# A change to a kernel

A Trainium2 kernel in raw Bass. Each change is traced through the code before it is run; then its result is given, and at the end why.

## The inputs

The reference program's inputs, by name, type and shape:

~~~text
L0_attn_hidden_states: float32 [16, 512, 128]
L0_attn_c_attn_w: float32 [128, 384]
L0_attn_c_attn_b: float32 [384]
L0_attn_c_proj_w: float32 [128, 128]
L0_attn_c_proj_b: float32 [128]
L0_ffn_k0: bool [256, 512]
L0_ffn_k1: bool [512, 512]
L0_ffn_k2: bool [512, 128]
L0_ffn_s0: float32 []
L0_ffn_s1: float32 []
L0_ffn_s2: float32 []
~~~

## The kernel

This version passes the check below. Parts that the changes do not touch are left out, as marked.

~~~python
from contextlib import ExitStack
import concourse.bass as bass
from concourse import mybir
F32 = mybir.dt.float32
F32R = mybir.dt.float32r
BF16 = mybir.dt.bfloat16
ALU = mybir.AluOpType
ACT = mybir.ActivationFunctionType
AX = mybir.AxisListType
HEADS = 16
FOCUS = 1.6
EPS = 1e-5
NEG = -3.0e38
PLACES = (
    ("ffn1_0", -2, (0, 4), (0, 4)),
    ("ffn1_1", -2, (0, 4), (0, 4)),
    ("ffn1_2", -2, (0, 6), (0, 6)),
    ("v", 1, (0, 7), (0, 8)),
    ("ffn1_3", -2, (0, 9), (0, 9)),
    ("xT", 2, (0, 9), (0, 9)),
    ("tok_0", -1, (1, 1), (1, 1)),
    ("tok_1", -1, (1, 2), (1, 2)),
    ("tok_2", -1, (1, 2), (1, 3)),
    ("negmax1", 0, (1, 3), (1, 4)),
    ("tok_3", -1, (1, 5), (1, 5)),
    ("q", 2, (1, 5), (1, 5)),
    ("k", 2, (1, 6), (1, 6)),
    ("ffn2T", -2, (1, 8), (2, 0)),
    ("ffn2", -2, (2, 2), (2, 3)),
    ("attnT", -1, (2, 3), (2, 3)),
    ("proj", -1, (2, 6), (2, 6)),
    ("x1T", -1, (3, 2), (3, 2)),
    ("negmax0", 1, (3, 3), (3, 4)),
# ... lines 34 to 36 left out
    ("ffn0_3", -1, (3, 9), (3, 9)),
)
BANK_USES = tuple((what, batch) for what, batch, _, _ in PLACES)
FFN2_STEPS = ((1, 8), (1, 8), (1, 9), (1, 9))
HIGH_STEPS = {"ffn1_0": (0, 4), "ffn1_1": (0, 5), "ffn1_2": (0, 7), "ffn1_3": (1, 3),
              "x1T": (3, 3), "ffn0_0": (3, 5), "ffn0_1": (3, 6), "ffn0_2": (3, 9), "ffn0_3": (3, 9)}
MIDDLE_STEP = (2, 2)
NEGMAX_SPLIT = (((3, 0), (3, 0), (3, 1), (3, 2)), ((1, 0), (1, 0), (1, 1), (1, 2)))
NEGMAX_ROWS = ((3, 5), (1, 5))
LN_VAR = ((2, 7), (2, 3))
LN_OUT = (((3, 0), (3, 0), (3, 0), (3, 0)), ((2, 7), (2, 7), (2, 7), (2, 7)))
SUM_STEPS = (1, 3, 5, 7)
SUMS_OUT = 9
UNROLL = 2
class At:
    def __init__(self, c, reg=None):
        self.c, self.reg = c, reg
    def __add__(self, k):
        return At(self.c + k, self.reg)
    def times(self, per, plus=0):
        k = self.c * per + plus
        return k if self.reg is None else self.reg * (UNROLL * per) + k
    @property
    def parity(self):
        return self.c % 2
def block_kernel(nc, x, w_qkv, b_qkv, w_proj, b_proj, k0, k1, k2, s0, s1, s2, out):
    B, S, D = x.shape
    H, R = HEADS, D // HEADS
    P = 128
    T = S // P
    F = k0.shape[1]
    FT = F // P
    SCALE = float(R) ** -0.5
    G = 4
    STEPS = 10
    HALF = H // 2
    MAX_RING = 3
    QK_ROWS, MAX_ROW = 72, 72
    ALL_ROWS = MAX_ROW + 3
    FIRST, LAST = -2, B + 1
    LOOP = (3, B - 3)
    assert (D, H, T, FT, R) == (128, 16, 4, 4, 8) and (LOOP[1] - LOOP[0]) % UNROLL == 0
    def live(b):
        return b.reg is not None or 0 <= b.c < B
    USES = len(BANK_USES)
# ... lines 82 to 85 left out
    def use(n, what):
        before = [d for w, d in BANK_USES[:[w for w, _ in BANK_USES].index(what)]]
        if n.reg is None:
            i = used_before[n.c] + sum(0 <= n.c + d < B for d in before)
            return i % 2, i // 2 + 1
        i = used_before[LOOP[0]] + USES * (n.c - LOOP[0]) + len(before)
        return i % 2, n.reg * (UNROLL * USES // 2) + (i // 2 + 1)
    def use_of(b, what):
        return use(b + -dict(BANK_USES)[what], what)
    with ExitStack() as ctx:
        def sb(name, shape, dt=F32):
            return ctx.enter_context(nc.sbuf_tensor(name, shape, dt))
        def sem(name):
            return ctx.enter_context(nc.semaphore(name))
        score_ps = ctx.enter_context(nc.psum_tensor("score_ps", [P, 2, S], F32))
        max_ps = ctx.enter_context(nc.psum_tensor("max_ps", [P, MAX_RING, S], F32))
        av_ps = ctx.enter_context(nc.psum_tensor("av_ps", [P, S], F32))
        bank_ps = ctx.enter_context(nc.psum_tensor("bank_ps", [P, 2, S], F32))
# ... lines 104 to 107 left out
        minus_half = sb("minus_half", [P, T])
        one = sb("one", [1, P])
        exp_one = sb("exp_one", [1, 1])
        wc = sb("wc", [P, 3 * D])
        wqk = sb("wqk", [P, 2, P])
        wp = sb("wp", [P, D])
        ones_bf = sb("ones_bf", [3, S], BF16)
        bqk = sb("bqk", [P, 2])
        bv = sb("bv", [P, D])
        bp = sb("bp", [P, D])
        scales = sb("scales", [P, 3])
        scales2 = sb("scales2", [P, 3])
        w0 = sb("w0", [P, F], F32R)
        w1 = sb("w1", [P, FT, F], F32R)
        w2 = sb("w2", [P, FT, D], F32R)
        stack = [sb(f"stack{i}", [P, H, 2, S], BF16) for i in range(2)]
        x_in = sb("x_in", [P, T, D])
        x_res = sb("x_res", [P, T, D])
        xT = sb("xT", [P, S])
        qk = sb("qk", [P, 2, S])
        parts = sb("parts", [P, 6, S], BF16)
        vaug = [sb(f"vaug{i}", [P, T, H, R + 1]) for i in range(2)]
        negmax = sb("negmax", [P, 2, T, HALF])
        negmax_rest = sb("negmax_rest", [P, 2, T, HALF])
        negmax_parts = sb("negmax_parts", [P, 2, T, 3, HALF], BF16)
        negmaxT = sb("negmaxT", [3 * HALF, 2, S], BF16)
        e = [sb(f"e{i}", [P, STEPS, S]) for i in range(2)]
        avT = sb("avT", [P, G, S])
        recip = sb("recip", [P, 2, H])
        attn = sb("attn", [P, T, D])
        attnT = sb("attnT", [P, S])
        res1 = sb("res1", [P, T, D])
        x1 = sb("x1", [P, T, D])
        stats = sb("stats", [P, 2, T, 6])
        moments = sb("moments", [P, 2, T, 2])
        var_eps = sb("var_eps", [P, 2, T])
        rstd = sb("rstd", [P, 2, T])
        neg_mean = sb("neg_mean", [P, 2, T])
        shift = sb("shift", [P, 2, T])
# ... lines 147 to 150 left out
        h_lo = [sb(f"h{i}_lo", [P, FT, S], F32R) for i in range(2)]
        res2 = sb("res2", [P, T, D])
        raw0 = e[0][:, 0:2, :].rearrange("p a s -> p (a s)").bitcast(mybir.dt.uint8)[:, 0:2 * F]
        raw1 = e[0][:, 2:4, :].rearrange("p a s -> p (a s)").bitcast(mybir.dt.uint8)[:, 0:FT * F]
        raw2 = e[0][:, 4:5, :].rearrange("p a s -> p (a s)").bitcast(mybir.dt.uint8)[:, 0:FT * D]
        w0_half = e[0][:, 5, :]
        w_loaded = sem("w_loaded")
        ffn_loaded = sem("ffn_loaded")
        consts_step = sem("consts_step")
        consts_ready = sem("consts_ready")
        ones_in = [sem(f"ones{i}_in") for i in range(2)]
        setup_step = sem("setup_step")
        x_loaded = sem("x_loaded")
        xres_loaded = sem("xres_loaded")
        xres_biased = sem("xres_biased")
        bank_full = [sem(f"bank{i}_full") for i in range(2)]
        bank_free = [sem(f"bank{i}_free") for i in range(2)]
        split_step = sem("split_step")
        stacked = [sem(f"stacked{i}") for i in range(2)]
        v_ready = sem("v_ready")
        max_scored = sem("max_scored")
        max_taken = sem("max_taken")
        negmax_step = sem("negmax_step")
        negmax_in = [sem(f"negmax_in{i}") for i in range(2)]
        scored = sem("scored")
# ... lines 176 to 188 left out
        def run(eng, iteration):
            for n in range(FIRST, LOOP[0]):
                iteration(At(n))
            with eng.Fori(0, (LOOP[1] - LOOP[0]) // UNROLL) as i:
                for u in range(UNROLL):
                    iteration(At(LOOP[0] + u, i))
            for n in range(LOOP[1], LAST + 1):
                iteration(At(n))
        def wait_full(eng, u):
            eng.wait_ge(bank_full[u[0]], u[1])
        def wait_free(eng, u):
            eng.wait_ge(bank_free[u[0]], u[1])
        def apart(eng):
            eng.nop(nofuse=True)
        def ahead(n, g):
            return (n, 3) if g == 0 else (n + 1, g + -1)
        def last_batch(b):
            return b.reg is None and b.c == B - 1
        def full_slot(b, k):
            return (b.c * 9 + k) % 2
        @block.sync
        def _(sp):
# ... lines 211 to 226 left out
                         k2.rearrange("(a p) n -> p a n", p=P)).then_inc(ffn_loaded, 16)
            for i, s in enumerate((s0, s1, s2)):
                sp.dma_start(scales[:, i:i + 1], s.partition_broadcast(P)).then_inc(ffn_loaded, 16)
            sp.wait_ge(consts_ready, 1)
            for i in range(2):
                sp.dma_start(stack[i][MAX_ROW:ALL_ROWS, :, 1, :],
                             ones_bf[:].unsqueeze(1).broadcast_to([3, H, S])).then_inc(ones_in[i], 16)
            def stack_half(b, half, levels=(0, 1, 2)):
                for a in range(3):
                    for c in range(3):
                        row = R * (3 * a + c)
                        if max(a, c) in levels:
                            src = parts[64 * half:64 * half + 64, c:3 + a + 1:3 + a - c, :]
                            sp.dma_start(stack[b.parity][row:row + R, HALF * half:HALF * half + HALF, :, :],
                                         src).then_inc(stacked[half], 16)
            def store(b):
                sp.wait_ge(ln_step[1], b.times(4, 4))
                sp.dma_start(out_tok[b.times(1)], res2[:]).then_inc(stored, 16)
            def later_half(n):
                b = n + 1
                if not live(b) or (b.reg is None and b.c == 0):
                    return
                sp.wait_ge(split_step, b.times(3, 3))
                apart(sp)
                if live(n + -1):
                    sp.wait_ge(scored, (n + -1).times(G * STEPS, 4 * STEPS))
                stack_half(b, 1)
            def earlier_half(n):
# ... lines 255 to 257 left out
                if b.reg is None and b.c == 0:
                    wait_free(sp, use_of(b, "q"))
                    wait_free(sp, use_of(b, "k"))
                    stack_half(b, 0, levels=(0,))
                    sp.wait_ge(split_step, 2)
                    stack_half(b, 0, levels=(1,))
                    sp.wait_ge(split_step, 3)
                    stack_half(b, 0, levels=(2,))
                    stack_half(b, 1)
                    return
                sp.wait_ge(split_step, b.times(3, 3))
                apart(sp)
                if live(n):
# ... lines 271 to 288 left out
        def _(pool):
            step = 0
            for t, v in ((ident, 0.0), (ident_bf, 0.0), (future_bf, 0.0), (mult, FOCUS)):
                nc.gpsimd.memset(t[:], v).then_inc(consts_step, 1)
                step += 1
            nc.gpsimd.memset(minus_half[:], -0.5).then_inc(consts_step, 1)
            nc.gpsimd.memset(one[:], 1.0).then_inc(consts_step, 1)
            nc.gpsimd.memset(ones_bf[:], 1.0).then_inc(consts_step, 1)
            step += 3
            pool.wait_ge(consts_step, step)
            for t in (ident, ident_bf):
                nc.gpsimd.affine_select(out=t[:], in_=t[:], compare_op=ALU.not_equal, fill=1.0, base=0,
                                        pattern=[[-1, P]], channel_multiplier=1).then_inc(consts_step, 1)
            nc.gpsimd.affine_select(out=future_bf[:], in_=future_bf[:], compare_op=ALU.is_ge, fill=NEG, base=0,
                                    pattern=[[1, P]], channel_multiplier=-1).then_inc(consts_step, 1)
            first_end = max(1, S // 3)
            second_end = max(first_end + 1, 2 * S // 3)
            step += 3
            for h, base, sign in ((0, first_end - 1, -1), (1, -first_end, 1), (2, -second_end, 1),
                                  (1, second_end - 1, -1)):
                pool.wait_ge(consts_step, step)
                nc.gpsimd.affine_select(out=mult[:, :, h:h + 1], in_=mult[:, :, h:h + 1], compare_op=ALU.is_ge,
                                        fill=1.0, base=base, pattern=[[sign * P, T], [0, 1]],
                                        channel_multiplier=sign).then_inc(consts_step, 1)
                step += 1
            pool.wait_ge(consts_step, step)
            nc.gpsimd.memset(recip[:], 1.0).then_inc(consts_ready, 1)
            pool.wait_ge(consts_ready, 1)
            def split(b, k):
                if k == 0:
                    wait_free(pool, use_of(b, "q"))
                    wait_free(pool, use_of(b, "k"))
                else:
                    pool.wait_ge(split_step, b.times(3, k))
                if k == 0:
                    ins = nc.gpsimd.tensor_tensor(qk[:], qk[:], parts[:, 0:4:3, :], ALU.subtract)
                else:
                    ins = nc.gpsimd.tensor_tensor(parts[:, 2:6:3, :], qk[:], parts[:, 1:5:3, :], ALU.subtract)
                ins.then_inc(split_step, 1)
            def mask(n, g, k):
                buf = e[g % 2]
                if k == 0:
                    after, blocks = 4, (buf[:, 0:4, 0:P],)
                elif k == 1:
                    after, blocks = 8, (buf[:, 4:8, 0:P], buf[:, 4:8, 3 * P:S])
                else:
                    halves = buf[:, 8:10, :].rearrange("p h (a c) -> p (h a) c", c=2 * P)
                    after, blocks = 10, (halves[:, :, 0:P],)
                pool.wait_ge(exped, n.times(G * STEPS, STEPS * g + after))
                apart(pool)
                for ap in blocks:
                    last = nc.gpsimd.affine_select(out=ap, in_=ap, compare_op=ALU.is_ge, fill=0.0, base=0,
                                                   pattern=[[0, 4], [1, P]], channel_multiplier=-1)
                last.then_inc(masked, 1)
            def low_part(b, layer, m):
                k = 1 + FT * layer + m
                pool.wait_ge(hi_ready, b.times(9, k + 1))
                nc.gpsimd.tensor_tensor(h_lo[layer][:, m, :], full[:, full_slot(b, k), :],
                                        h_hi[layer][:, m, :].bitcast(F32), ALU.subtract).then_inc(split_ready, 1)
            def rstd_of(b, i):
                pool.wait_ge(ln_step[i], b.times(4, 3))
                nc.gpsimd.tensor_tensor(rstd[:, i, :], var_eps[:, i, :], minus_half[:],
                                        ALU.pow).then_inc(rstd_ready[i], 1)
                pool.wait_ge(rstd_ready[i], b.times(2, 1))
                nc.gpsimd.tensor_tensor(shift[:, i, :], neg_mean[:, i, :], rstd[:, i, :],
                                        ALU.mult).then_inc(rstd_ready[i], 1)
            def iteration(n):
                def low(layer, m):
                    b = n + (-2 if layer else -1)
                    if live(b) and not last_batch(b):
                        low_part(b, layer, m)
                def bias_residual():
                    b = n + -1
                    if live(b):
                        pool.wait_ge(xres_loaded, b.times(16, 16))
                        nc.gpsimd.tensor_tensor(x_res[:], x_res[:], bp[:].unsqueeze(1).broadcast_to([P, T, D]),
                                                ALU.add).then_inc(xres_biased, 1)
                def split_qk(k):
                    b = n + 2
                    if live(b) and not (b.reg is None and b.c == 0):
                        split(b, k)
                def rstd_of_layer(i):
                    b = n + (-2 if i else -1)
                    if live(b):
                        rstd_of(b, i)
                def masks(g, k):
                    if live(n):
                        mask(n, g, k)
                masks(0, 0)
                low(1, 0)
                low(1, 1)
                masks(0, 1)
                low(1, 2)
                masks(0, 2)
                low(1, 3)
                masks(1, 0)
                bias_residual()
                masks(1, 1)
                split_qk(0)
                masks(1, 2)
                rstd_of_layer(1)
                split_qk(2)
                masks(2, 0)
                rstd_of_layer(0)
                masks(2, 1)
                masks(2, 2)
                masks(3, 0)
                low(0, 0)
# ... lines 397 to 404 left out
        def _(act):
            act.wait_ge(consts_ready, 1)
            nc.scalar.activation(exp_one[:], one[0:1, 0:1], ACT.Exp)
            act.wait_ge(w_loaded, 16 * 8)
            def take(u, out_ap, func, **kw):
                wait_full(act, u)
                nc.scalar.activation(out_ap, bank_ps[:, u[0], :], func, **kw).then_inc(bank_free[u[0]], 1)
            def exp(n, g, t):
                act.wait_ge(scored, n.times(G * STEPS, STEPS * g + t + 1))
                if n.reg is None and n.c == 0 and g == 0 and t == 0:
                    act.wait_ge(setup_step, 8)
                if t == 0 and not (n.reg is None and n.c * G + g < 2):
                    act.wait_ge(summed, n.times(G, g - 1))
                nc.scalar.activation(e[g % 2][:, t, :], score_ps[:, t % 2, :], ACT.Exp,
                                     scale=SCALE).then_inc(exped, 1)
            def sums_out(b, g):
                act.wait_ge(summed, b.times(G, g + 1))
                if g == 0 and (b.reg is not None or b.c > 0):
                    wait_full(act, use_of(b + -1, "tok_3"))
                nc.scalar.activation(avT[:, g, :], av_ps[:], ACT.Copy).then_inc(av_out, 1)
            def activation_out(b, k, what, func, **kw):
                if b.reg is not None or b.c * 9 + k >= 2:
                    act.wait_ge(split_ready, b.times(9, k - 1))
                take(use_of(b, what), full[:, full_slot(b, k), :], func, **kw)
            def layernorm_out(b, i, t, src, dst):
                if t == 0:
                    act.wait_ge(rstd_ready[i], b.times(2, 2))
                ins = nc.scalar.activation(dst[:, t, :], src[:, t, :], ACT.Identity,
                                           scale=rstd[:, i, t:t + 1], bias=shift[:, i, t:t + 1])
                if t == T - 1:
                    ins.then_inc(ln_step[i], 1)
            def negmax_rows(b, half):
                wait_free(act, use_of(b, f"negmax{half}"))
                nc.scalar.dma_start(stack[b.parity][MAX_ROW:ALL_ROWS, HALF * half:HALF * half + HALF, 0, :],
                                    negmaxT[:, half, :]).then_inc(negmax_in[half], 16)
            def iteration(n):
                for g in range(G):
                    for t in range(STEPS):
                        if live(n):
                            exp(n, g, t)
                        if (g, t) == NEGMAX_ROWS[0] and live(n + 1):
                            negmax_rows(n + 1, 0)
                        if (g, t) == NEGMAX_ROWS[1] and live(n):
                            negmax_rows(n, 1)
                        for i in range(T):
                            if (g, t) == LN_OUT[0][i] and live(n + -1):
                                layernorm_out(n + -1, 0, i, res1, x1)
                            if (g, t) == LN_OUT[1][i] and live(n + -2):
                                layernorm_out(n + -2, 1, i, res2, res2)
                        if t == SUMS_OUT:
                            if g == 0 and live(n + -1):
                                sums_out(n + -1, 3)
                            if g > 0 and live(n):
                                sums_out(n, g - 1)
                        for what, d, _, step in PLACES:
# ... lines 460 to 464 left out
                            if what == "xT":
                                if live(n + 1):
                                    wait_full(act, use_of(n + 1, "v"))
                                take(use_of(b, what), xT[:], ACT.Copy)
                            if what in ("q", "k"):
                                i = "qk".index(what)
                                if i == 0 and (b.reg is not None or b.c > 0):
                                    for half in range(2):
                                        act.wait_ge(stacked[half], b.times(9 * 16))
                                u = use_of(b, what)
                                wait_full(act, u)
                                nc.scalar.activation(parts[:, 3 * i, :], bank_ps[:, u[0], :], ACT.Identity,
                                                     bias=bqk[:, i:i + 1])
                                take(u, qk[:, i, :], ACT.Identity, bias=bqk[:, i:i + 1])
                            if what == "ffn2T":
                                take(use_of(b, what), attnT[:], ACT.Identity, scale=scales2[:, 2:3])
                            if what == "attnT":
                                take(use_of(b, what), attnT[:], ACT.Copy)
                            if what == "x1T":
                                activation_out(b, 0, what, ACT.Copy)
                            if what[:4] == "ffn0":
                                activation_out(b, 1 + int(what[5]), what, ACT.Relu, scale=scales[:, 0:1])
                        if (g, t) == MIDDLE_STEP and live(n + 2):
                            act.wait_ge(split_step, (n + 2).times(3, 1))
                            nc.scalar.activation(parts[:, 1:5:3, :], qk[:], ACT.Copy).then_inc(split_step, 1)
            run(act, iteration)
        @block.vector
        def _(dve):
            nc.vector.memset(av_ps[:], 0.0).then_inc(setup_step, 1)
            for i in range(2):
                nc.vector.memset(vaug[i][:, :, :, R:R + 1], 1.0).then_inc(setup_step, 1)
# ... lines 496 to 508 left out
            dve.wait_ge(ffn_loaded, 16 * 6)
            nc.vector.tensor_scalar(scales2[:], scales[:], 2.0, None, ALU.mult).then_inc(setup_step, 1)
            nc.vector.tensor_scalar(w0_half, raw0[:, F:2 * F], -2.0, None, ALU.mult).then_inc(setup_step, 1)
            dve.wait_ge(setup_step, 7)
            nc.vector.scalar_tensor_tensor(w0[:], raw0[:, 0:F], 2.0, w0_half, ALU.mult, ALU.add)
            nc.vector.tensor_scalar(w1[:].rearrange("p a n -> p (a n)"), raw1, 2.0, -1.0, ALU.mult, ALU.add)
            nc.vector.tensor_scalar(w2[:].rearrange("p a n -> p (a n)"), raw2, 2.0, -1.0, ALU.mult,
                                    ALU.add).then_inc(setup_step, 1)
            wait_free(dve, use_of(At(0), "q"))
            wait_free(dve, use_of(At(0), "k"))
            nc.vector.tensor_tensor(qk[:], qk[:], parts[:, 0:4:3, :], ALU.subtract).then_inc(split_step, 1)
            dve.wait_ge(split_step, 2)
            nc.vector.tensor_tensor(parts[:, 2:6:3, :], qk[:], parts[:, 1:5:3, :],
                                    ALU.subtract).then_inc(split_step, 1)
            def take_max(b, g, t):
                buf = max_ps[:, (STEPS * g + t) % MAX_RING, :]
                half, h = g // 2, G * (g % 2)
                dve.wait_ge(max_scored, b.times(G * STEPS, STEPS * g + t + 1))
                if t < 4:
                    ins = nc.vector.reduce_max(negmax[:, half, 3, h + t:h + t + 1], buf, AX.X, negate=True)
                elif t < 8:
                    i = h + t - 4
                    nc.vector.reduce_max(negmax[:, half, 2, i:i + 1], buf[:, 0:3 * P], AX.X, negate=True)
                    ins = nc.vector.reduce_max(negmax[:, half, 0, i:i + 1], buf[:, 3 * P:S], AX.X, negate=True)
                else:
                    i = h + 2 * (t - 8)
                    ins = nc.vector.reduce_max(negmax[:, half, 1, i:i + 2],
                                               buf.rearrange("p (h k) -> p h k", h=2), AX.X, negate=True)
                ins.then_inc(max_taken, 1)
            def split_negmax(b, half, k):
                m, r = negmax[:, half], negmax_rest[:, half]
# ... lines 540 to 550 left out
                else:
                    ins = nc.vector.tensor_tensor(lo, r, mid, ALU.subtract)
                ins.then_inc(negmax_step, 1)
            def take_negmaxT(b, half):
                u = use_of(b, f"negmax{half}")
                wait_full(dve, u)
                if b.reg is not None or b.c > 0:
                    dve.wait_ge(negmax_in[half], b.times(16))
                src = bank_ps[0:3 * HALF, u[0], :].bitcast(BF16)[:, 0:S]
                nc.vector.tensor_copy(negmaxT[:, half, :], src).then_inc(bank_free[u[0]], 1)
            def take_v(b):
                u = use_of(b, "v")
                wait_full(dve, u)
                va = vaug[b.parity]
                if b.reg is not None or b.c > 1:
                    dve.wait_ge(summed, b.times(G, -G))
                nc.vector.tensor_tensor(va[:, :, :, 0:R], bank_ps[:, u[0], :].rearrange("p (t h r) -> p t h r", t=T, r=R),
                                        bv[:].rearrange("p (h r) -> p h r", r=R).unsqueeze(1).broadcast_to([P, T, H, R]),
                                        ALU.add).then_inc(bank_free[u[0]], 1)
                wait_free(dve, u)
                nc.vector.tensor_tensor(va[:, :, 0:3, 0:R], va[:, :, 0:3, 0:R],
                                        mult[:].unsqueeze(3).broadcast_to([P, T, 3, R]), ALU.mult).then_inc(v_ready, 1)
            def normalise(b, t):
                u = use_of(b, f"tok_{t}")
                wait_full(dve, u)
                src = bank_ps[:, u[0], :].rearrange("p (h c) -> p h c", c=32)
                nc.vector.reciprocal(recip[:, t % 2, :].unsqueeze(2), src[:, :, R:R + 1]).then_inc(recip_ready, 1)
                dve.wait_ge(recip_ready, b.times(T, t + 1))
                nc.vector.tensor_tensor(attn[:, t, :].rearrange("p (h r) -> p h r", r=R), src[:, :, 0:R],
                                        recip[:, t % 2, :].unsqueeze(2).broadcast_to([P, H, R]),
                                        ALU.mult).then_inc(bank_free[u[0]], 1)
            def layernorm_stats(i, src, u):
                wait_free(dve, u)
                for t in range(T):
                    ins = nc.vector.bn_stats(stats[:, i, t, :], src[:, t, :])
                ins.then_inc(ln_step[i], 1)
            def layernorm_var(b, i):
                dve.wait_ge(ln_step[i], b.times(4, 1))
                apart(dve)
                for t in range(T):
                    ins = nc.vector.bn_aggr(moments[:, i, t, :], stats[:, i, t, :])
                ins.then_inc(ln_step[i], 1)
                dve.wait_ge(ln_step[i], b.times(4, 2))
                nc.vector.tensor_scalar(neg_mean[:, i, :].unsqueeze(2), moments[:, i, :, 0:1], -1.0, None, ALU.mult)
                nc.vector.tensor_scalar(var_eps[:, i, :].unsqueeze(2), moments[:, i, :, 1:2], EPS, None,
                                        ALU.add).then_inc(ln_step[i], 1)
            def high_part(b, k, hi, what):
                wait_free(dve, use_of(b, what))
                nc.vector.tensor_copy(hi, full[:, full_slot(b, k), :]).then_inc(hi_ready, 1)
            def low_part(b, k, hi, lo):
                dve.wait_ge(hi_ready, b.times(9, k + 1))
                nc.vector.tensor_tensor(lo, full[:, full_slot(b, k), :], hi.bitcast(F32),
                                        ALU.subtract).then_inc(split_ready, 1)
            def iteration(n):
                for g in range(G):
                    for t in range(STEPS):
# ... lines 607 to 609 left out
                        for what, d, _, step in PLACES:
# ... lines 611 to 619 left out
                            if what == "ffn2":
                                u = use_of(b, what)
                                wait_full(dve, u)
                                if b.reg is not None or b.c > 0:
                                    dve.wait_ge(stored, b.times(16))
                                nc.vector.tensor_tensor(
                                    res2[:].rearrange("p t d -> p (t d)"), bank_ps[:, u[0], :],
                                    x1[:].rearrange("p t d -> p (t d)"), ALU.add).then_inc(bank_free[u[0]], 1)
                                layernorm_stats(1, res2, u)
                            if what == "proj":
                                u = use_of(b, what)
                                wait_full(dve, u)
                                dve.wait_ge(xres_biased, b.times(1, 1))
                                nc.vector.tensor_tensor(res1[:].rearrange("p t d -> p (t d)"), bank_ps[:, u[0], :],
                                                        x_res[:].rearrange("p t d -> p (t d)"),
                                                        ALU.add).then_inc(bank_free[u[0]], 1)
                                layernorm_stats(0, res1, u)
                        for what, step in HIGH_STEPS.items():
# ... lines 638 to 660 left out
        def _(pe):
            pe.wait_ge(consts_ready, 1)
            pe.wait_ge(w_loaded, 16 * 8)
            pe.wait_ge(setup_step, 5)
            def claim(u):
                if not (isinstance(u[1], int) and u[1] == 1):
                    pe.wait_ge(bank_free[u[0]], u[1] + -1)
                return bank_ps[:, u[0], :]
            def transposes(u, sources, into=None):
                bank = claim(u)
                for i, src in enumerate(sources):
                    last = nc.tensor.transpose(bank[:, P * i:P * i + P], src, ident[:])
                last.then_inc(bank_full[u[0]], 1)
            def max_scores(b, g, t):
                i = STEPS * g + t
                st, out_ap = stack[b.parity], max_ps[:, i % MAX_RING, :]
                if t == 0 and g % 2 == 0:
                    pe.wait_ge(stacked[g // 2], b.times(9 * 16, 9 * 16))
                last_use = i - MAX_RING
                if i < MAX_RING:
                    last_use = max(j - G * STEPS for j in range(G * STEPS) if j % MAX_RING == i)
                if not (b.reg is None and b.c == 0 and last_use < 0):
                    pe.wait_ge(max_taken, b.times(G * STEPS, last_use + 1))
                def part(h, qt, col):
                    width = P * (qt + 1)
                    nc.tensor.matmul(out_ap[:, col:col + width], st[0:QK_ROWS, h, 0, P * qt:P * qt + P],
                                     st[0:QK_ROWS, h, 1, 0:width], start=True, stop=False)
                    return nc.tensor.matmul(out_ap[:, col + width - P:col + width], future_bf[:], ident_bf[:],
                                            start=False, stop=True)
# ... lines 690 to 694 left out
                else:
                    part(G * g + 2 * (t - 8), 1, 0)
                    last = part(G * g + 2 * (t - 8) + 1, 1, 2 * P)
                last.then_inc(max_scored, 1)
            def scores(n, g, t):
                st, out_ap = stack[n.parity], score_ps[:, t % 2, :]
                if t == 0 and g == 0 and n.reg is None and n.c < 2:
                    pe.wait_ge(ones_in[n.c], 16)
                if t == 0 and g % 2 == 0:
                    pe.wait_ge(negmax_in[g // 2], n.times(16, 16))
                if not (n.reg is None and n.c == 0 and g == 0 and t < 2):
                    pe.wait_ge(exped, n.times(G * STEPS, STEPS * g + t - 1))
                def part(h, kt, col):
                    width = S - P * kt
                    return nc.tensor.matmul(out_ap[:, col:col + width], st[0:ALL_ROWS, h, 1, P * kt:P * kt + P],
                                            st[0:ALL_ROWS, h, 0, P * kt:S], start=True, stop=True)
                if t < 4:
                    last = part(G * g + t, 0, 0)
                elif t < 8:
                    part(G * g + t - 4, 1, 0)
                    last = part(G * g + t - 4, 3, 3 * P)
                else:
                    part(G * g + 2 * (t - 8), 2, 0)
                    last = part(G * g + 2 * (t - 8) + 1, 2, 2 * P)
                last.then_inc(scored, 1)
            def sums(b, g, kt, order):
                if order == 0:
                    pe.wait_ge(masked, b.times(3 * G, 3 * g + 1))
                    if g == 0:
                        pe.wait_ge(v_ready, b.times(1, 1))
                    if not (b.reg is None and b.c == 0 and g == 0):
                        pe.wait_ge(av_out, b.times(G, g))
                elif order == 1:
                    pe.wait_ge(masked, b.times(3 * G, 3 * g + 2))
                elif order == 3:
                    pe.wait_ge(masked, b.times(3 * G, 3 * g + 3))
                for j in range(G):
                    if kt == 0:
# ... lines 733 to 744 left out
            def negmax_transposes(b, half):
                u = use_of(b, f"negmax{half}")
                pe.wait_ge(negmax_step, b.times(8, 4 * half + 4))
                bank = claim(u).bitcast(BF16)
                for qt in range(T):
                    last = nc.tensor.transpose(bank[0:3 * HALF, P * qt:P * qt + P],
                                               negmax_parts[:, half, qt].rearrange("p c h -> p (c h)"), ident_bf[:])
                last.then_inc(bank_full[u[0]], 1)
            def token_transposes(b, t):
                if t == 0:
                    pe.wait_ge(av_out, b.times(G, G))
                transposes(use_of(b, f"tok_{t}"), [avT[:, g, P * t:P * t + P] for g in range(G)])
            def ffn(b, what, pairs, splits=()):
                u = use_of(b, what)
                bank = claim(u)
                for i, (w, hi, lo) in enumerate(pairs):
                    if splits:
                        pe.wait_ge(split_ready, b.times(9, splits[i]))
                    nc.tensor.matmul(bank, w, hi, start=(i == 0), stop=False)
                    last = nc.tensor.matmul(bank, w, lo, start=False, stop=(i == len(pairs) - 1))
                last.then_inc(bank_full[u[0]], 1)
            def fill(n, g, t):
                b = n + -2
                for k in range(FT):
                    if (g, t) != FFN2_STEPS[k] or not live(b):
                        continue
                    u = use_of(b, "ffn2T")
                    pe.wait_ge(split_ready, b.times(9, 6 + k))
                    if k == 0:
                        claim(u)
# ... lines 775 to 782 left out
            def fill_bank(b, what):
# ... lines 784 to 790 left out
                if what == "v":
                    bank = claim(u)
                    wait_free(pe, use_of(b, "xT"))
                    for kt in range(T):
                        last = nc.tensor.matmul(bank[:, P * kt:P * kt + P], xT[:, P * kt:P * kt + P],
                                                wc[:, 2 * D:3 * D], start=True, stop=True)
                    last.then_inc(bank_full[u[0]], 1)
                if what == "xT":
                    pe.wait_ge(x_loaded, b.times(16, 16))
                    transposes(u, [x_in[:, i, :] for i in range(T)])
                if what[:3] == "tok":
                    token_transposes(b, int(what[4]))
                if what in ("q", "k"):
                    bank = claim(u)
                    wait_free(pe, use_of(b, "xT"))
                    nc.tensor.matmul(bank, wqk[:, "qk".index(what), :], xT[:],
                                     start=True, stop=True).then_inc(bank_full[u[0]], 1)
                if what == "ffn2":
                    wait_free(pe, use_of(b, "ffn2T"))
                    transposes(u, [attnT[:, P * i:P * i + P] for i in range(T)])
                if what == "attnT":
                    wait_free(pe, use_of(b, "tok_3"))
                    transposes(u, [attn[:, i, :] for i in range(T)])
                if what == "proj":
                    bank = claim(u)
                    wait_free(pe, use_of(b, "attnT"))
                    for i in range(T):
                        last = nc.tensor.matmul(bank[:, P * i:P * i + P], attnT[:, P * i:P * i + P], wp[:],
                                                start=True, stop=True)
                    last.then_inc(bank_full[u[0]], 1)
                if what == "x1T":
                    pe.wait_ge(ln_step[0], b.times(4, 4))
                    transposes(u, [x1[:, i, :] for i in range(T)])
                if what[:4] == "ffn0":
                    m = int(what[5])
                    if m == 0 and b.reg is None and b.c == 0:
                        pe.wait_ge(setup_step, 8)
                    ffn(b, what, [(w0[:, P * m:P * m + P], x1_hi[:], x1_lo[:])], splits=(1,) if m == 0 else ())
            def iteration(n):
# ... lines 830 to 845 left out
_INS = ["L0_attn_hidden_states", "L0_attn_c_attn_w", "L0_attn_c_attn_b", "L0_attn_c_proj_w", "L0_attn_c_proj_b",
        "L0_ffn_k0", "L0_ffn_k1", "L0_ffn_k2", "L0_ffn_s0", "L0_ffn_s1", "L0_ffn_s2"]
def kernel(**inputs):
# ... lines 849 to 854 left out
    for name in _INS:
        a = _np.ascontiguousarray(inputs[name])
        arrays[f"in_{name}"] = a
        args.append(nc.dram_tensor(f"in_{name}", a.shape, _mybir.dt.from_np(a.dtype), kind="ExternalInput").ap())
    shape = arrays[f"in_{_INS[0]}"].shape
    args.append(nc.dram_tensor("out_x", shape, _mybir.dt.float32, kind="ExternalOutput").ap())
# ... lines 861 to 864 left out
~~~

## The check

Each version is built for the chip and then run in the instruction-level simulator with its race detector on. The run must end, and the outputs must be finite and agree with the reference within bounds. A version can fail by a data race, a semaphore race, a deadlock, NaN or inf, wrong values, a read of memory that it has not written, or a refusal by the build. The simulator fills memory that was never written with NaN and refuses most reads of bytes that still belong to an earlier tile.

## Change 1, to the kernel above

~~~diff
--- before.py
+++ after.py
@@ -18,13 +18,13 @@
     ("v", 1, (0, 7), (0, 8)),
     ("ffn1_3", -2, (0, 9), (0, 9)),
     ("xT", 2, (0, 9), (0, 9)),
-    ("tok_0", -1, (1, 1), (1, 1)),
-    ("tok_1", -1, (1, 2), (1, 2)),
-    ("tok_2", -1, (1, 2), (1, 3)),
-    ("negmax1", 0, (1, 3), (1, 4)),
-    ("tok_3", -1, (1, 5), (1, 5)),
-    ("q", 2, (1, 5), (1, 5)),
-    ("k", 2, (1, 6), (1, 6)),
+    ("q", 2, (1, 0), (1, 1)),
+    ("k", 2, (1, 1), (1, 2)),
+    ("tok_0", -1, (1, 2), (1, 2)),
+    ("tok_1", -1, (1, 3), (1, 3)),
+    ("negmax1", 0, (1, 4), (1, 4)),
+    ("tok_2", -1, (1, 5), (1, 5)),
+    ("tok_3", -1, (1, 6), (1, 6)),
     ("ffn2T", -2, (1, 8), (2, 0)),
     ("ffn2", -2, (2, 2), (2, 3)),
     ("attnT", -1, (2, 3), (2, 3)),
@@ -40,7 +40,7 @@
 FFN2_STEPS = ((1, 8), (1, 8), (1, 9), (1, 9))
 HIGH_STEPS = {"ffn1_0": (0, 4), "ffn1_1": (0, 5), "ffn1_2": (0, 7), "ffn1_3": (1, 3),
               "x1T": (3, 3), "ffn0_0": (3, 5), "ffn0_1": (3, 6), "ffn0_2": (3, 9), "ffn0_3": (3, 9)}
-MIDDLE_STEP = (2, 2)
+MIDDLE_STEP = (1, 5)
 NEGMAX_SPLIT = (((3, 0), (3, 0), (3, 1), (3, 2)), ((1, 0), (1, 0), (1, 1), (1, 2)))
 NEGMAX_ROWS = ((3, 5), (1, 5))
 LN_VAR = ((2, 7), (2, 3))
@@ -56,6 +56,9 @@
     def times(self, per, plus=0):
         k = self.c * per + plus
         return k if self.reg is None else self.reg * (UNROLL * per) + k
+    def of_parity(self, per, plus=0):
+        k = self.c // 2 * per + plus
+        return k if self.reg is None else self.reg * per + k
     @property
     def parity(self):
         return self.c % 2
@@ -111,7 +114,6 @@
         wc = sb("wc", [P, 3 * D])
         wqk = sb("wqk", [P, 2, P])
         wp = sb("wp", [P, D])
-        ones_bf = sb("ones_bf", [3, S], BF16)
         bqk = sb("bqk", [P, 2])
         bv = sb("bv", [P, D])
         bp = sb("bp", [P, D])
@@ -125,7 +127,7 @@
         x_res = sb("x_res", [P, T, D])
         xT = sb("xT", [P, S])
         qk = sb("qk", [P, 2, S])
-        parts = sb("parts", [P, 6, S], BF16)
+        parts = [sb(f"parts{i}", [P, 6, S], BF16) for i in range(2)]
         vaug = [sb(f"vaug{i}", [P, T, H, R + 1]) for i in range(2)]
         negmax = sb("negmax", [P, 2, T, HALF])
         negmax_rest = sb("negmax_rest", [P, 2, T, HALF])
@@ -137,7 +139,6 @@
         attn = sb("attn", [P, T, D])
         attnT = sb("attnT", [P, S])
         res1 = sb("res1", [P, T, D])
-        x1 = sb("x1", [P, T, D])
         stats = sb("stats", [P, 2, T, 6])
         moments = sb("moments", [P, 2, T, 2])
         var_eps = sb("var_eps", [P, 2, T])
@@ -154,6 +155,7 @@
         raw1 = e[0][:, 2:4, :].rearrange("p a s -> p (a s)").bitcast(mybir.dt.uint8)[:, 0:FT * F]
         raw2 = e[0][:, 4:5, :].rearrange("p a s -> p (a s)").bitcast(mybir.dt.uint8)[:, 0:FT * D]
         w0_half = e[0][:, 5, :]
+        ones_bf = e[1][:, 0, :].bitcast(BF16)[0:3, 0:S]
         w_loaded = sem("w_loaded")
         ffn_loaded = sem("ffn_loaded")
         consts_step = sem("consts_step")
@@ -166,7 +168,7 @@
         bank_full = [sem(f"bank{i}_full") for i in range(2)]
         bank_free = [sem(f"bank{i}_free") for i in range(2)]
         split_step = sem("split_step")
-        stacked = [sem(f"stacked{i}") for i in range(2)]
+        stacked = [[sem(f"stacked{i}_half{half}") for half in range(2)] for i in range(2)]
         v_ready = sem("v_ready")
         max_scored = sem("max_scored")
         max_taken = sem("max_taken")
@@ -230,15 +232,15 @@
             sp.wait_ge(consts_ready, 1)
             for i in range(2):
                 sp.dma_start(stack[i][MAX_ROW:ALL_ROWS, :, 1, :],
-                             ones_bf[:].unsqueeze(1).broadcast_to([3, H, S])).then_inc(ones_in[i], 16)
+                             ones_bf.unsqueeze(1).broadcast_to([3, H, S])).then_inc(ones_in[i], 16)
             def stack_half(b, half, levels=(0, 1, 2)):
                 for a in range(3):
                     for c in range(3):
                         row = R * (3 * a + c)
                         if max(a, c) in levels:
-                            src = parts[64 * half:64 * half + 64, c:3 + a + 1:3 + a - c, :]
+                            src = parts[b.parity][64 * half:64 * half + 64, c:3 + a + 1:3 + a - c, :]
                             sp.dma_start(stack[b.parity][row:row + R, HALF * half:HALF * half + HALF, :, :],
-                                         src).then_inc(stacked[half], 16)
+                                         src).then_inc(stacked[b.parity][half], 16)
             def store(b):
                 sp.wait_ge(ln_step[1], b.times(4, 4))
                 sp.dma_start(out_tok[b.times(1)], res2[:]).then_inc(stored, 16)
@@ -293,7 +295,7 @@
                 step += 1
             nc.gpsimd.memset(minus_half[:], -0.5).then_inc(consts_step, 1)
             nc.gpsimd.memset(one[:], 1.0).then_inc(consts_step, 1)
-            nc.gpsimd.memset(ones_bf[:], 1.0).then_inc(consts_step, 1)
+            nc.gpsimd.memset(ones_bf, 1.0).then_inc(consts_step, 1)
             step += 3
             pool.wait_ge(consts_step, step)
             for t in (ident, ident_bf):
@@ -320,10 +322,11 @@
                     wait_free(pool, use_of(b, "k"))
                 else:
                     pool.wait_ge(split_step, b.times(3, k))
+                pt = parts[b.parity]
                 if k == 0:
-                    ins = nc.gpsimd.tensor_tensor(qk[:], qk[:], parts[:, 0:4:3, :], ALU.subtract)
+                    ins = nc.gpsimd.tensor_tensor(qk[:], qk[:], pt[:, 0:4:3, :], ALU.subtract)
                 else:
-                    ins = nc.gpsimd.tensor_tensor(parts[:, 2:6:3, :], qk[:], parts[:, 1:5:3, :], ALU.subtract)
+                    ins = nc.gpsimd.tensor_tensor(pt[:, 2:6:3, :], qk[:], pt[:, 1:5:3, :], ALU.subtract)
                 ins.then_inc(split_step, 1)
             def mask(n, g, k):
                 buf = e[g % 2]
@@ -380,14 +383,14 @@
                 masks(0, 1)
                 low(1, 2)
                 masks(0, 2)
+                bias_residual()
+                split_qk(0)
+                masks(1, 0)
                 low(1, 3)
-                masks(1, 0)
-                bias_residual()
+                split_qk(2)
                 masks(1, 1)
-                split_qk(0)
                 masks(1, 2)
                 rstd_of_layer(1)
-                split_qk(2)
                 masks(2, 0)
                 rstd_of_layer(0)
                 masks(2, 1)
@@ -448,7 +451,7 @@
                             negmax_rows(n, 1)
                         for i in range(T):
                             if (g, t) == LN_OUT[0][i] and live(n + -1):
-                                layernorm_out(n + -1, 0, i, res1, x1)
+                                layernorm_out(n + -1, 0, i, res1, res1)
                             if (g, t) == LN_OUT[1][i] and live(n + -2):
                                 layernorm_out(n + -2, 1, i, res2, res2)
                         if t == SUMS_OUT:
@@ -469,11 +472,13 @@
                             if what in ("q", "k"):
                                 i = "qk".index(what)
                                 if i == 0 and (b.reg is not None or b.c > 0):
+                                    act.wait_ge(split_step, b.times(3))
+                                if i == 0 and (b.reg is not None or b.c > 1):
                                     for half in range(2):
-                                        act.wait_ge(stacked[half], b.times(9 * 16))
+                                        act.wait_ge(stacked[b.parity][half], b.of_parity(9 * 16))
                                 u = use_of(b, what)
                                 wait_full(act, u)
-                                nc.scalar.activation(parts[:, 3 * i, :], bank_ps[:, u[0], :], ACT.Identity,
+                                nc.scalar.activation(parts[b.parity][:, 3 * i, :], bank_ps[:, u[0], :], ACT.Identity,
                                                      bias=bqk[:, i:i + 1])
                                 take(u, qk[:, i, :], ACT.Identity, bias=bqk[:, i:i + 1])
                             if what == "ffn2T":
@@ -486,7 +491,7 @@
                                 activation_out(b, 1 + int(what[5]), what, ACT.Relu, scale=scales[:, 0:1])
                         if (g, t) == MIDDLE_STEP and live(n + 2):
                             act.wait_ge(split_step, (n + 2).times(3, 1))
-                            nc.scalar.activation(parts[:, 1:5:3, :], qk[:], ACT.Copy).then_inc(split_step, 1)
+                            nc.scalar.activation(parts[n.parity][:, 1:5:3, :], qk[:], ACT.Copy).then_inc(split_step, 1)
             run(act, iteration)
         @block.vector
         def _(dve):
@@ -516,9 +521,9 @@
                                     ALU.add).then_inc(setup_step, 1)
             wait_free(dve, use_of(At(0), "q"))
             wait_free(dve, use_of(At(0), "k"))
-            nc.vector.tensor_tensor(qk[:], qk[:], parts[:, 0:4:3, :], ALU.subtract).then_inc(split_step, 1)
+            nc.vector.tensor_tensor(qk[:], qk[:], parts[0][:, 0:4:3, :], ALU.subtract).then_inc(split_step, 1)
             dve.wait_ge(split_step, 2)
-            nc.vector.tensor_tensor(parts[:, 2:6:3, :], qk[:], parts[:, 1:5:3, :],
+            nc.vector.tensor_tensor(parts[0][:, 2:6:3, :], qk[:], parts[0][:, 1:5:3, :],
                                     ALU.subtract).then_inc(split_step, 1)
             def take_max(b, g, t):
                 buf = max_ps[:, (STEPS * g + t) % MAX_RING, :]
@@ -624,7 +629,7 @@
                                     dve.wait_ge(stored, b.times(16))
                                 nc.vector.tensor_tensor(
                                     res2[:].rearrange("p t d -> p (t d)"), bank_ps[:, u[0], :],
-                                    x1[:].rearrange("p t d -> p (t d)"), ALU.add).then_inc(bank_free[u[0]], 1)
+                                    res1[:].rearrange("p t d -> p (t d)"), ALU.add).then_inc(bank_free[u[0]], 1)
                                 layernorm_stats(1, res2, u)
                             if what == "proj":
                                 u = use_of(b, what)
@@ -675,7 +680,7 @@
                 i = STEPS * g + t
                 st, out_ap = stack[b.parity], max_ps[:, i % MAX_RING, :]
                 if t == 0 and g % 2 == 0:
-                    pe.wait_ge(stacked[g // 2], b.times(9 * 16, 9 * 16))
+                    pe.wait_ge(stacked[b.parity][g // 2], b.of_parity(9 * 16, 9 * 16))
                 last_use = i - MAX_RING
                 if i < MAX_RING:
                     last_use = max(j - G * STEPS for j in range(G * STEPS) if j % MAX_RING == i)
@@ -698,8 +703,9 @@
                 last.then_inc(max_scored, 1)
             def scores(n, g, t):
                 st, out_ap = stack[n.parity], score_ps[:, t % 2, :]
-                if t == 0 and g == 0 and n.reg is None and n.c < 2:
-                    pe.wait_ge(ones_in[n.c], 16)
+                if t == 0 and g == 0 and n.reg is None and n.c == 0:
+                    pe.wait_ge(ones_in[0], 16)
+                    pe.wait_ge(ones_in[1], 16)
                 if t == 0 and g % 2 == 0:
                     pe.wait_ge(negmax_in[g // 2], n.times(16, 16))
                 if not (n.reg is None and n.c == 0 and g == 0 and t < 2):
@@ -820,7 +826,7 @@
                     last.then_inc(bank_full[u[0]], 1)
                 if what == "x1T":
                     pe.wait_ge(ln_step[0], b.times(4, 4))
-                    transposes(u, [x1[:, i, :] for i in range(T)])
+                    transposes(u, [res1[:, i, :] for i in range(T)])
                 if what[:4] == "ffn0":
                     m = int(what[5])
                     if m == 0 and b.reg is None and b.c == 0:
~~~

### Trace

**Step 1. The hunks in order.**
- `PLACES`: q and k go to (1,0)/(1,1) and (1,1)/(1,2), ahead of the tok and negmax1 entries. Touches the two `bank_ps` banks and `bank_full`/`bank_free`.
- `MIDDLE_STEP` (2,2) → (1,5).
- New `of_parity`.
- `ones_bf` becomes a view of `e[1][:,0,:]`.
- `parts` becomes two buffers.
- `x1` goes, `res1` stands in.
- `stacked` becomes [parity][half]; `stack_half` reads `parts[b.parity]`.
- Pool: `memset(ones_bf)`, split operands, and the order of `bias_residual`, `split_qk` and `low(1,3)`.
- ACT: in-place layernorm, new `split_step` wait, `of_parity` wait, middle split.
- DVE: setup splits and the ffn2 operand.
- PE: `stacked` wait, both `ones_in` waits, x1T source.

**Step 2. Bank numbering.** Seven entries replace seven, so `USES` keeps its count. Places 6 to 13 are now q, k, tok_0, tok_1, negmax1, tok_2, tok_3, ffn2T. Same-bank predecessors: q after ffn1_3, k after xT (both freed at (0,9)); tok_0 after q (ACT (1,1), PE (1,2)); tok_1 after k (ACT (1,2), PE (1,3)); negmax1 after tok_0 (DVE (1,2)); tok_2 after tok_1 (DVE (1,3)); tok_3 after negmax1 (DVE (1,4)); ffn2T after tok_2 (DVE (1,5), PE (1,8)). Each release stands before the refill, and `claim` waits for it, so one bank never has two users.
First trip n=-2: only xT, q, k of batch 0 are live, indices 0, 1, 2. `use` gives q (bank 1, count 1) and k (bank 0, count 2). The DVE setup waits use the same `use_of`, and PE and ACT reach both while needing from DVE only `setup_step` 5, which precedes that point.

**Step 3. Does any consumer depend on the old order?** `sums_out(n,0)` at (1,9) waits for tok_3 of n-1 full, now filled at (1,6). tok_0 waits `av_out` 4(n-1)+4, written by `sums_out(n-1,3)` at (0,9), before PE's (1,2). q and k wait for xT free, at (0,9). negmax1 at (1,4) needs `negmax_step` 8n+8, whose splits are at (1,0) to (1,2). ACT's `negmax_rows` at (1,5) waits on DVE's (1,4). No edge points backward.

**Step 4. Overwriting `qk`.** ACT writes q of b=n+2 at (1,1). The last reader of the old `qk` is split step 3 of b-1. `act.wait_ge(split_step, b.times(3))` covers it: for b=1 the value is 3, from the DVE setup; for b=5 it is 15, after batch 4's third. Pool issued that in the previous iteration, so no cycle.

**Step 5. Overwriting `parts`.** Batch b reuses the buffer of b-2. The wait is `stacked[b.parity][half] >= of_parity(144)`. b=2: 1·144, batch 0's nine DMAs of 16. In the loop c=5 gives 2·144 (batches 1 and 3), c=6 gives 3·144 (0, 2 and 4), and each register trip adds 144, matching a step of two batches. After the loop the constant form agrees. b=0 and b=1 find fresh buffers. `parts[n.parity]` in the middle step has the parity of n+2; at n=-1 Python gives 1, right for batch 1.

**Step 6. Can b+2's DMA increments satisfy a wait meant for b?** Batch b+2's stack DMAs wait `split_step` 3(b+2)+3, whose first step follows ACT's q, and ACT's q follows the full count of batch b for both halves. PE waits `of_parity(144,144)`, exactly all of batch b. The Trainium skill's DMA page warns about in-flight DMAs sharing a semaphore; here the complete sum of a batch is awaited before the next batch on that semaphore. Batches n+1 and n+2, which may overlap in flight, have separate semaphores. Closed.

**Step 7. Does later_half read `parts` during a write?** It serves b=n+1, parity opposite to n+2, while ACT writes n+2. Its stack destination still waits `scored` of n-1. Part of `earlier_half` is left out; its visible branch still waits `split_step` b·3+3.

**Step 8. Pool order and deadlock.** `split_qk(0)` now waits for k free, ACT (1,2), before `masks(1,0)`. PE before that needs only `masks(0,*)`; group 1's masks are wanted by `sums` at (2,1). `split_qk(2)` waits for ACT's (1,5), which needs no group 1 mask: `exp` there needs scores and `summed` of the preceding groups. `low(1,3)` now follows exped (1,3); PE wants its `split_ready` 9 at (1,9). ACT between (1,0) and (1,5) does not call `activation_out`, so does not need it. `bias_residual` moved before `masks(1,0)`. Could SP's load stand behind something needing that mask? SP's order is left out, but SP's `earlier_half` needs `split_step` 3, after the bias in both orders, and SP's later half needs the previous iteration's scores.

**Step 9. `res1` in place.** proj writes `res1` for n-1 at (2,6). The old value is read by ffn2 of n-2 on DVE at (2,3), then `layernorm_stats` holds DVE on `wait_free` for that instruction. So the read is complete before the overwrite. PE's x1T reads ended before ACT took that bank and DVE waited for its release, in the previous iteration. ACT's in-place write waits `rstd_ready[0]` 2(n-1)+2, after `ln_step[0]` 3, after the `bn_stats` reads. x1T waits `ln_step[0]` 4. ffn2 sees the normalised value through the x1T, FFN and bank chain. At n=B+1 ffn2 reads batch B-1 and proj is not live, so nothing is lost.

**Step 10. `ones_bf` in `e[1]`.** Pool writes three partitions, 1024 bytes; `consts_ready` follows the `consts_step` wait, and SP waits for it. The first exp into `e[1]` is (0,1,0), after `scored` 11; PE's very first `scores` waits both `ones_in` at 16. Thus both DMAs have read the bytes. The second wait, for stack 1's DMA, is present. The printed setup views use only `e[0]`; lines 496 to 508 are left out.

**Step 11. Space.** Growth is 6144 − 1024 − 2048 = 3072 bytes. The printed tensors: stack 65536, e 40960, parts 12288, `w0`/`w1`/`w2` 12288, avT 8192, `vaug` 4608, qk 4096, `h_lo` 16384, and 2048 each for `x_in`, `x_res`, `xT`, `negmaxT`, `attn`, `attnT`, `res1`, `res2` (16384), with about 6.1 KiB of small ones: near 187000. The left-out tensors, if `h_hi` is 16384, `full` 4096, `x1_hi`/`x1_lo` 4096 and constants about 1070, bring about 212500, against about 208 KiB in the Trainium skill's SBUF page. It fits narrowly on those inferred shapes, with padding of small tensors near 120 bytes. The exact total cannot be formed.

**Step 12. Legality.** GpSimd's new operands are all SBUF. The bf16 view starts at a 4-byte multiple. Two more semaphores are a small addition to the printed ones.

**Step 13. Weighing.** No fault stands. The riskiest access is the overwrite of double-buffered `parts`, closed by `act.wait_ge(stacked[b.parity][half], b.of_parity(9 * 16))`; next the `e[1]` alias, closed by `pe.wait_ge(ones_in[1], 16)`. Space is the residual doubt. The forecast is a pass.

Verdict before the run: it passes the check (chance of passing: 86 in 100).

### Result

The version passed the check. It also gave the right result on a Trainium2 chip.

## Why change 1 passed

A near version failed with a semaphore race:

~~~text
SemaphoreRace: SP (I-109) increments semaphore 116:stacked1 from 144 to 160 and is not ordered after PE (I-4602)'s wait for it >= 144, which can be met by SP (I-85) (incremented it to 16), SP (I-86) (incremented it to 32), SP (I-87) (incremented it to 48), SP (I-88) (incremented it to 64), SP (I-89) (incremented it to 80), SP (I-90) (incremented it to 96), SP (I-91) (incremented it to 112), SP (I-92) (incremented it to 128), SP (I-93) (incremented it to 144) and also by SP (I-86) (incremented it to 32), SP (I-87) (incremented it to 48), SP (I-88) (incremented it to 64), SP (I-89) (incremented it to 80), SP (I-90) (incremented it to 96), SP (I-91) (incremented it to 112), SP (I-92) (increment [cut]
~~~

From that version to this one:

~~~diff
--- before.py
+++ after.py
@@ -57,4 +57,7 @@
         k = self.c * per + plus
         return k if self.reg is None else self.reg * (UNROLL * per) + k
+    def of_parity(self, per, plus=0):
+        k = self.c // 2 * per + plus
+        return k if self.reg is None else self.reg * per + k
     @property
     def parity(self):
@@ -166,5 +169,5 @@
         bank_free = [sem(f"bank{i}_free") for i in range(2)]
         split_step = sem("split_step")
-        stacked = [sem(f"stacked{i}") for i in range(2)]
+        stacked = [[sem(f"stacked{i}_half{half}") for half in range(2)] for i in range(2)]
         v_ready = sem("v_ready")
         max_scored = sem("max_scored")
@@ -238,5 +241,5 @@
                             src = parts[b.parity][64 * half:64 * half + 64, c:3 + a + 1:3 + a - c, :]
                             sp.dma_start(stack[b.parity][row:row + R, HALF * half:HALF * half + HALF, :, :],
-                                         src).then_inc(stacked[half], 16)
+                                         src).then_inc(stacked[b.parity][half], 16)
             def store(b):
                 sp.wait_ge(ln_step[1], b.times(4, 4))
@@ -473,5 +476,5 @@
                                 if i == 0 and (b.reg is not None or b.c > 1):
                                     for half in range(2):
-                                        act.wait_ge(stacked[half], b.times(9 * 16, -9 * 16))
+                                        act.wait_ge(stacked[b.parity][half], b.of_parity(9 * 16))
                                 u = use_of(b, what)
                                 wait_full(act, u)
@@ -678,5 +681,5 @@
                 st, out_ap = stack[b.parity], max_ps[:, i % MAX_RING, :]
                 if t == 0 and g % 2 == 0:
-                    pe.wait_ge(stacked[g // 2], b.times(9 * 16, 9 * 16))
+                    pe.wait_ge(stacked[b.parity][g // 2], b.of_parity(9 * 16, 9 * 16))
                 last_use = i - MAX_RING
                 if i < MAX_RING:
~~~

The riskiest change is letting `stack_half` DMAs of adjacent batches overlap. Before the change, ACT waited for `stacked[half] >= b.times(9 * 16)` before it overwrote the single `parts`. Batch 1's split, and so its DMAs, therefore came after all of batch 0's. With two `parts` buffers that wait reaches back two batches, so batch 1's DMAs may run beside batch 0's.

The near version still counted both batches on `stacked[half]`. In its message, SP I-109 takes `stacked1` from 144 to 160 and is not ordered after PE I-4602's wait for 144. I-85 to I-93 can meet that wait, and so can a set that starts at I-86. I-109 is likely one of batch 1's nine. PE could then read a `stack` row that has not landed. The DMA page gives the same rule: two DMAs in flight on one semaphore can fill each other's count.

Here `then_inc(stacked[b.parity][half], 16)` separates adjacent batches, and PE waits `b.of_parity(9 * 16, 9 * 16)`. Batch b+2 shares batch b's semaphore. Its DMAs follow `split_step`, which follows ACT's `b.of_parity(9 * 16)` wait, so all 144 of batch b have arrived first. In `later_half`, the `scored` wait on batch n-1 also puts PE's earlier wait first.

The trace in hindsight. The forecast was right. Step 6 decided it, with the counts from step 5 (144 for b=2, 288 for c=5, 432 for c=6). It proved that batch b's increments are complete before those of b+2, which is enough; the `scored` wait quoted in step 7 also places PE's wait before the increments of b+2 for `later_half`.

Step 8 is false in "needs only `masks(0,*)`": in group 0 PE also sums group 3 of batch n-1, which `sums_out(n-1,3)` at (0,9) needs. Those masks were issued an iteration earlier, so no cycle follows.

Step 8's (2,1) for `sums` and SP's order rest on left-out lines, as does step 11's total near 212500 on guessed shapes. The pass settles that the build finds space and that the simulated run ends.

To carry over. When a buffer is doubled and the wait guarding its reuse moves back a batch, check every semaphore that DMAs of adjacent batches share: a count of one batch's increments may then be met by a mix of two, unless the later batch's increments are ordered after the wait or after the increments that it counts. Here a semaphore for each parity, with matching counts, keeps adjacent batches apart.
